# A change to a kernel

A Trainium2 kernel in raw Bass for eight cores. Each change is traced through the code before it is run; then its result is given, and at the end why.

## The inputs

The reference program's inputs, by name, type and shape, before any split over the cores:

~~~text
x: float32 [32, 64, 128]
ctx_1024: float32 [32, 1601, 128]
L0_xattn_Wq: float32 [128, 128]
L0_xattn_bq: float32 [128]
L0_xattn_Wk: float32 [128, 128]
L0_xattn_bk: float32 [128]
L0_xattn_Wv: float32 [128, 128]
L0_xattn_bv: float32 [128]
L0_xattn_Wo: float32 [128, 128]
L0_attn_w_qkv: float32 [128, 384]
L0_attn_b_qkv: float32 [384]
L0_attn_a_q: float32 [8, 16]
L0_attn_b_q: float32 [16, 8]
L0_attn_a_v: float32 [8, 16]
L0_attn_b_v: float32 [16, 8]
L0_attn_w_proj: float32 [128, 128]
L0_attn_b_proj: float32 [128]
L0_ffn_gate_w: float32 [8, 128]
L0_ffn_w1: float32 [8, 512, 128]
L0_ffn_w2: float32 [8, 128, 512]
L0_ffn_w3: float32 [8, 512, 128]
~~~

## The kernel

This version passes the check below. Parts that the changes do not touch are left out, as marked.

~~~python
from contextlib import ExitStack
import concourse.bass as bass
from concourse import mybir
import numpy as np
F32 = mybir.dt.float32
BF16 = mybir.dt.bfloat16
U32 = mybir.dt.uint32
I32 = mybir.dt.int32
ALU = mybir.AluOpType
ACT = mybir.ActivationFunctionType
AX = mybir.AxisListType
CORES = 8
B_ALL, N, C = 32, 64, 128
B = B_ALL // CORES
M = 1601
H, D = 16, 8
T = B * N
TILES = T // 128
PAIRS = H // 2
GROUPS = 2
GP = PAIRS // GROUPS
MT = -(-M // 128)
MPAD = MT * 128
# ... lines 24 to 27 left out
SLOT_STEP = 8
CELL = 64
MAX_ROWS = [6, 7, 14]
CUTS = [(0, 402), (402, 400), (802, 400), (1202, 399)]
NCUT = len(CUTS)
UC = GP * NCUT
# ... lines 34 to 61 stand in the diff
HT = HID // 128
EPS = 1e-5
ROOT_BITS = float(0x5f3759df)
ROOT_STEPS = 3
ROOT_OPS = 2 + 3 * ROOT_STEPS - 1
SCALE = float(D) ** -0.5
# ... lines 68 to 75 stand in the diff
STAGES = ["turn", "q", "k", "v", "s0", "s1", "w0", "w1", "values", "project", "turn again", "gate"]
STAGE = {name: n for n, name in enumerate(STAGES)}
A_FROM = GROUPS * (B // TILES) + 1
# ... lines 79 to 91 left out
BASE = [("WqT0", 128), ("WkT0", 128), ("bq0", 1), ("bk0", 1), ("block_heads", 2)]
# ... lines 93 to 97 left out
    return sum(w for _, w in pack)
def column(pack, name):
    at = 0
# ... lines 101 to 104 left out
INS = {
    "x": (T, C), "ctxT": (B, C, M), "first": (128, width(FIRST)), "base": (128, width(BASE)),
    "cross": (128, width(CROSS)),
    "self": (128, width(SELF)), "lora": (R, width(LORAS)),
    "W1T": (C, EXPERTS, HID), "W3T": (C, EXPERTS, HID), "W2T": (128, EXPERTS, HT, C),
}
def neighbour(b, g, k):
# ... lines 112 to 121 stand in the diff
    u = GROUPS * b + g
    chunks = [(u + 1, n) for n in range(ahead(u + 1), UC)] + [(u + 2, n) for n in range(ahead(u + 2))]
# ... lines 124 to 130 stand in the diff
        for g in range(GROUPS):
            order += [c for c in s1_chunks(b, g) if c]
    return order
S1_NUMBER = {c: n for n, c in enumerate(s1_order())}
def s1_bank(n):
    banks = FIRST_BANKS if n < UC else S1_BANKS
    return banks[n % len(banks)]
def s1_before(n):
    return max((i + 1 for i in range(n) if s1_bank(i) == s1_bank(n)), default=0)
def values_at():
    at, kept = {}, []
    for pair in range(MT * GROUPS * B // 2):
# ... lines 143 to 149 left out
def uses():
    out = [("m", 0, 0)]
    for b in range(B):
        for g in range(GROUPS):
            for s in range(MT):
                if (c := k_at(b, g, s)) is not None:
                    out.append(("k", b + 2, c))
                if g == 1 and s in V_AT and b + 1 < B:
# ... lines 158 to 164 stand in the diff
                out += [("a", 0, STAGE[n]) for n in SHARED if STAGE_AT[n] == MT * (GROUPS * b + g - A_FROM) + s]
# ... lines 166 to 175 stand in the diff
        return where.enter_context(nc.sbuf_tensor(name, shape, dt))
    def sem(name):
        return ctx.enter_context(nc.semaphore(name))
    def wait(eng, s, v):
        if v > 0:
            eng.wait_ge(s, v)
    def unit(b, g):
        return GROUPS * b + g
    def there(b, g=0):
        return 0 <= b < B
# ... lines 186 to 188 left out
        for name, at in STAGE_AT.items():
# ... lines 190 to 200 left out
    with ctx:
        x_all = sb("x_all", [128, TILES, C])
        first = sb("first_sb", [128, width(FIRST)])
        base = sb("base_sb", [128, width(BASE)])
# ... lines 205 to 209 left out
        def of_first(n):
            return first[:, column(FIRST, n)]
# ... lines 212 to 217 left out
        def of_base(n):
            return base[:, column(BASE, n)]
# ... lines 220 to 233 left out
        xnT = sb("xnT", [128, T])
        bo = sb("bo", [128, C])
        mxc = sb("mxc", [128, 2, GP, NCUT])
# ... lines 237 to 242 left out
        lwq = sb("lwq", [128, HG, BLOCKS, 32])
# ... lines 244 to 249 left out
        V2 = sb("V2", [128, B, PAIRS, 32])
# ... lines 251 to 264 left out
        Kpart = sb("Kpart", [128, 2, 3, M], BF16, where=early)
        Krest = sb("Krest", [128, NCUT, CUTS[0][1]], where=early)
        Qst = sb("Qst", [128, PAIRS, T], BF16, where=early)
        Kst = sb("Kst", [128, 2, PAIRS, MPAD], BF16, where=early)
        V = sb("V", [128, 2, MT, PAIRS, 32], where=early)
# ... lines 270 to 284 left out
        ps = ctx.enter_context(nc.psum_tensor("ps", [128, 8, 512], F32))
        psS2 = ps[:, 3:6, :]
        psO = ps[:, 6, :]
        psM = ps[:, 7, :]
        def k_bank(b, c):
            return psM if b >= 2 else ps[:, front_bank("k", b, c), :]
        def v_bank(b, c):
# ... lines 292 to 307 stand in the diff
        made = sem("made")
        warm_made = sem("warm_made")
        qst_made = sem("qst_made")
        nmp_made = sem("nmp_made")
        pads = sem("pads")
        ln_stat = sem("ln_stat")
        ln_std = sem("ln_std")
        root = sem("root")
        ln_tr = sem("ln_tr")
        ln_ev = sem("ln_ev")
        proj = sem("proj")
# ... lines 319 to 324 left out
        q0_proj = sem("q0_proj")
        q0_ev = sem("q0_ev")
        kmid_done = sem("kmid_done")
        kf_done = sem("kf_done")
        khi1_done = sem("khi1_done")
# ... lines 330 to 332 left out
        krest2_done = sem("krest2_done")
        kmid2_done = sem("kmid2_done")
        klo_done = sem("klo_done")
        bank_full = sem("bank_full")
        v_done = sem("v_done")
        s1_done = sem("s1_done")
        max_done = sem("max_done")
# ... lines 340 to 391 left out
        def inverse_deviations(eng, n):
            k = (n - 1) // 2
            y, x, t = (a[:, k:k + 1] for a in (rstd, var_eps, newton))
            done = ROOT_OPS * (n - 1)
            for step in range(ROOT_STEPS):
                eng.wait_ge(root, done + 3 * step + 2)
                eng.tensor_scalar(t, y, y, x, ALU.mult, ALU.mult).then_inc(root, 1)
                eng.wait_ge(root, done + 3 * step + 3)
                eng.tensor_scalar(t, t, -0.5, 1.5, ALU.mult, ALU.add).then_inc(root, 1)
                eng.wait_ge(root, done + 3 * step + 4)
                eng.tensor_tensor(y, y, t, ALU.mult).then_inc(root if step < ROOT_STEPS - 1 else ln_stat, 1)
            eng.wait_ge(ln_stat, 4 * n + 3)
        block = ctx.enter_context(nc.Block())
        @block.sync
        def _(sp):
# ... lines 407 to 419 stand in the diff
                for s in range(SLOTS):
                    sp.dma_start(Qst[s::SLOT_STEP, :, :], qparts[:, Q_PART[s], :]).then_inc(qall_in, 16)
            def k_slots(b, g, parts=(0, 1, 2)):
                for s in range(SLOTS):
                    if K_PART[s] in parts:
                        sp.dma_start(Kst[s::SLOT_STEP, b % 2, GP * g:GP * g + GP, 0:M],
                                     Kpart[group_rows(g), b % 2, K_PART[s], :]).then_inc(kst_in[b % 2][g], 16)
            def k_stack(b):
                sp.wait_ge(klo_done, NCUT * (b + 1))
# ... lines 429 to 438 stand in the diff
            k_slots(0, 0, (2,))
# ... lines 440 to 445 stand in the diff
            sp.wait_ge(klo_done, 2 * NCUT)
            k_slots(1, 0, (2,))
            k_slots(1, 1)
            sp.dma_start(selfw[:], t["self"]).then_inc(self_in, 16)
            sp.dma_start(lora[:], t["lora"]).then_inc(self_in, 16)
            sp.wait_ge(bank_full, 1 + USE["v", 0, NV - 1])
            sp.dma_start(ctx_of[3], t["ctxT"][3]).then_inc(ctx_in[3], 16)
            k_stack(2)
            sp.wait_ge(s2_done, pairs_with(0))
            sp.dma_start(W3T[:], t["W3T"]).then_inc(ffn_in, 16)
            k_stack(3)
            sp.wait_ge(bank_full, 1 + USE["v", 2, NV - 1])
            sp.dma_start(W1T[:], t["W1T"]).then_inc(ffn_in, 16)
            sp.wait_ge(bank_full, 1 + USE["v", B - 1, NV - 1])
            for done in kst_in[0]:
                sp.wait_ge(done, 2 * 16 * SLOTS)
            sp.dma_start(W2T[:], t["W2T"]).then_inc(ffn_in, 16)
            for k in range(TILES):
                sp.wait_ge(y_done, 1 + max(j for j, (e, tiles) in enumerate(JOBS) if k in tiles))
                sp.dma_start(out[128 * k:128 * k + 128], x_all[:, k, :]).then_inc(o_out, 16)
            sp.wait_ge(o_out, 16 * TILES)
        @block.gpsimd
# ... lines 468 to 491 stand in the diff
            def k_high(b, c):
                at, w = CUTS[c]
                n = NCUT * (b - 2) + c
                if c == 0:
                    for done in kst_in[b % 2]:
                        pool.wait_ge(done, 16 * SLOTS)
                pool.wait_ge(kf_done, NCUT * (b - 1) + c + 1)
                high, rest = Kpart[:, b % 2, 0, at:at + w], rest_of(b, c)
                nc.gpsimd.tensor_copy(high, rest).then_inc(khi2_done, 1)
# ... lines 501 to 506 stand in the diff
                pool.wait_ge(den_done, 3 * u + 3)
                nc.gpsimd.tensor_tensor(On[:, g, :], O[:, g, :], den[:, g, :], ALU.mult).then_inc(norm_done, 1)
                pool.wait_ge(norm_done, u + 1)
# ... lines 510 to 520 left out
            def k_rest(b, c):
                at, w = CUTS[c]
                pool.wait_ge(khi1_done, NCUT * b + c + 1)
                rest = rest_of(b, c)
# ... lines 525 to 530 stand in the diff
            k_rest(1, 0)
            for c in range(1, NCUT):
# ... lines 533 to 539 stand in the diff
                p = P2[:, n % 2, :].rearrange("p (a k) -> p a k", k=N)
                nc.gpsimd.tensor_tensor(p, p, den2[:, n % 2, :].unsqueeze(2).broadcast_to((128, 8, N)), ALU.mult)\
                  .then_inc(c_norm, 1)
# ... lines 543 to 553 stand in the diff
                if b == B - 1:
                    for n in range(2):
                        weights(n)
                divide(b, 0)
            divide(B - 1, 1)
# ... lines 559 to 563 left out
        def _(pe):
            mm = nc.tensor.matmul
            def turn_tiles(n, bank):
                pe.wait_ge(ln_stat, 4 * n + 4)
                for k in norm_tiles(n):
                    at = 128 * (k - norm_tiles(n)[0])
                    last = nc.tensor.transpose(bank[:, at:at + 128], xn[:, k, :], ident)
                last.then_inc(ln_tr, 1)
            def bank(kind, b, c):
# ... lines 573 to 579 left out
                if last == "l":
                    read, count = ((lora_ev, 1), (wq2_done, 1), (lora_ev, 7), (lora_ev, 8))[cc]
                    pe.wait_ge(read, count)
# ... lines 583 to 586 left out
            def bank_in_front(kind, b, c):
                before = IN_RING.index((kind, b, c)) - 4
                if before >= 0:
                    last, bb, cc = IN_RING[before]
                    pe.wait_ge({("k", 0): krest0_done, ("k0", 0): k0_done, ("k", 1): kf_done}[last, bb], cc + 1)
# ... lines 592 to 599 stand in the diff
                at, w = CUTS[c]
                if b >= 2:
                    bank("k", b, c)
                else:
                    bank_in_front("k", b, c)
                if b and c == 0:
                    pe.wait_ge(ctx_in[b], 16)
                if b == 0 and c % HC == 0:
                    pe.wait_ge(ctx0_in[c // HC], 16)
                mm(k_bank(b, c)[:, 0:w], of_first("WkT"), ctx_of[b][:, at:at + w], start=True, stop=True)\
                    .then_inc(bank_full, 1)
            def v_chunk(b, c):
                if b:
                    bank("v", b, c)
                    pe.wait_ge(ctx_in[b], 16)
                else:
                    bank_in_front("v", 0, c)
                    if c == 0:
                        pe.wait_ge(cross_in, 16)
                for m in range(VT * c, min(VT * c + VT, MT)):
                    w = 128 if m < MT - 1 else LAST_ROWS
                    last = mm(v_bank(b, c)[0:w, 128 * (m - VT * c):128 * (m - VT * c) + 128],
                              ctx_of[b][:, 128 * m:128 * m + w], of_cross("WvT"), start=True, stop=True)
                last.then_inc(bank_full, 1)
            def first_s1(c):
                at, w = CUTS[c]
                for j in range(GP):
                    number = S1_NUMBER[0, 0, GP * c + j]
                    if j == 0:
                        pe.wait_ge(k0_done, c + 1)
                    if number == 0:
                        pe.wait_ge(q0_done, 1)
                    if number == FIRST_BANKS.index(7):
                        pe.wait_ge(proj_ev, 1)
                    wait(pe, max_done, s1_before(number))
                    block = slice(32 * j, 32 * j + 32)
                    mm(ps[:, s1_bank(number), 0:w], Q0[block, :], K0[block, at:at + w], start=True, stop=True)\
                        .then_inc(s1_done, 1)
            def s1(b, g, n):
                j, c = chunk_of(n)
                at, w = CUTS[c]
# ... lines 641 to 654 stand in the diff
                pe.wait_ge(nm_chain, 5 * unit(b, g) + 5)
                for j in range(GP):
                    swapped = j % 2 if b or g else 0
                    for h in range(2):
                        of = CELL * (h ^ swapped)
                        last = mm(psM[CELL * h:CELL * h + CELL, N * j:N * j + N], nmp[:, g, j, :], identb[:, of:of + CELL],
                                  start=True, stop=True)
# ... lines 662 to 675 stand in the diff
                                rows, at = CELL * h, GP * N * half + N * j
                                last = mm(psS2[k:k + KEYS, (2 * pair + h) % S2_BANKS, at:at + N],
                                          Kst[rows:rows + CELL, b % 2, GP * g + j, 128 * m + k:128 * m + k + KEYS],
                                          Qst[rows:rows + CELL, GP * g + j, N * b:N * b + N], start=True, stop=True)
                last.then_inc(s2_done, 1)
            def av(n):
                b, g, m = tile_of(n)
                if m == 0:
                    pe.wait_ge(v_done, NV * (b + 1))
                    pe.wait_ge(pads, FILLS.index(("V0", "V1")[b % 2]) + 1)
                    wait(pe, o_read, unit(b, g))
# ... lines 687 to 693 left out
            def project_out(b):
                bank("y", b, 0)
                pe.wait_ge(norm_done, unit(b, 1) + 1)
                r = N * (b % 2)
                for g in range(GROUPS):
                    for h in range(2):
                        last = mm(psM[r:r + N, 0:C], On[:, g, N * h:N * h + N], WoP[:, g, h, :],
                                  start=(g == 0 and h == 0), stop=(g == 1 and h == 1))
                last.then_inc(bank_full, 1)
            pe.wait_ge(warm_made, 1)
            for n in range(WARM):
# ... lines 705 to 731 stand in the diff
                    mm(psM[:, 0:128], of_cross("bv"), of_cross("WoT"), start=True, stop=True)
                    pe.wait_ge(self_in, 16 * 2)
                    mm(psM[:, 128:256], of_lora("aqT"), of_lora("bbq"), start=True, stop=True)
                    last = mm(psM[:, 256:384], of_lora("avT"), of_lora("bbv"), start=True, stop=True)
                if part == 1:
                    pe.wait_ge(lora_ev, 4)
                    last = mm(psM, of_self("wqT"), lwq[:].rearrange("p a b c -> p (a b c)"), start=True, stop=True)
# ... lines 739 to 744 left out
                if part == 3:
                    pe.wait_ge(lora_ev, 7)
                    last = mm(psM[:, 0:128], bv2[:], of_self("Wp"), start=True, stop=True)
                last.then_inc(bank_full, 1)
            def step(b, g):
                nxt = neighbour(b, g, 1)
                todo = s1_chunks(b, g)
                for m in range(MT):
# ... lines 753 to 762 stand in the diff
                    if g == 1 and m in V_AT and b + 1 < B:
                        v_chunk(b + 1, V_AT[m])
                    for tile in AV_AT.get(n, ()):
# ... lines 766 to 772 stand in the diff
                    if name := stage_at(late(b, g, m)):
                        stage(0, name)
            def stage(k, name):
                if k == 0 and name in SHARED:
                    bank("a", 0, STAGE[name])
                elif k == 0:
                    before = [n for n in STAGES[:STAGE[name]] if OWN_BANK.get(n) == OWN_BANK[name]]
                    pe.wait_ge(*(a_read(0, before[-1]) if before else (max_done, len(S1_NUMBER))))
                elif STAGE[name] < 2:
                    pe.wait_ge(max_done, len(S1_NUMBER))
                    pe.wait_ge(x1_done, B)
                else:
                    pe.wait_ge(*a_read(k, STAGES[STAGE[name] - 2]))
                to = a_bank(k, name)
# ... lines 787 to 789 left out
                elif name in ("q", "k"):
                    pe.wait_ge(ln_ev, 2 * k + 2)
                    w, done = (Wq2[:], q2_pe) if name == "q" else (of_self("wk"), k2_pe)
# ... lines 793 to 795 left out
                    last.then_inc(done, 1)
                elif name == "v":
                    pe.wait_ge(ln_ev, 2 * k + 2)
# ... lines 799 to 919 left out
        def _(act):
# ... lines 921 to 926 left out
            def evacuate(n, bank):
                act.wait_ge(ln_tr, n + 1)
                nc.scalar.activation(xnT[:, norm_columns(n)], bank[:, 0:128 * len(norm_tiles(n))], ACT.Copy)\
                  .then_inc(ln_ev, 1)
            def first_k_in(c):
                at, w = CUTS[c]
                act.wait_ge(bank_full, USE["k0", 0, c] + 1)
                nc.scalar.activation(K0[:, at:at + w], ps[:, front_bank("k0", 0, c), 0:w], ACT.Identity,
                                     bias=of_base("bk0")).then_inc(k0_done, 1)
            def k_in(b, c):
                at, w = CUTS[c]
                act.wait_ge(bank_full, USE["k", b, c] + 1)
                if b == 0:
                    nc.scalar.activation(Kpart[:, 0, 0, at:at + w], k_bank(0, c)[:, 0:w], ACT.Identity, bias=of_first("bk"))\
                      .then_inc(khi1_done, 1)
                    return
                if b > 1:
                    act.wait_ge(klo_done, NCUT * (b - 1) + c + 1)
                nc.scalar.activation(rest_of(b, c), k_bank(b, c)[:, 0:w], ACT.Identity, bias=of_first("bk"))\
                  .then_inc(kf_done, 1)
            def k_high(c):
                at, w = CUTS[c]
                act.wait_ge(kf_done, c + 1)
                nc.scalar.activation(Kpart[:, 1, 0, at:at + w], rest_of(1, c), ACT.Copy).then_inc(khi1_done, 1)
            def k_middle(b, c):
                at, w = CUTS[c]
                act.wait_ge(krest1_done if b else krest0_done, c + 1)
                nc.scalar.activation(Kpart[:, b, 1, at:at + w], rest_of(b, c), ACT.Copy).then_inc(kmid_done, 1)
            def v_in(b, c):
                n = min(VT, MT - VT * c)
                w = 128 if c < NV - 1 else LAST_ROWS
                act.wait_ge(bank_full, USE["v", b, c] + 1)
                if b >= 2 and c == 0:
                    act.wait_ge(av_done, MT * unit(b - 1, 0))
                nc.scalar.activation(V[0:w, b % 2, VT * c:VT * c + n, :, 0:16],
                                     v_bank(b, c)[0:w, 0:128 * n].rearrange("p (m a k) -> p m a k", a=PAIRS, k=16),
                                     ACT.Copy).then_inc(v_done, 1)
            def exp(n):
                act.wait_ge(s2_done, n // 2 + 1)
                wait(act, av_done, n // 2 * 2 + 2 - P_SLOTS)
                nc.scalar.activation(P[:, n % P_SLOTS, :], psS2[:, n % S2_BANKS, :], ACT.Exp).then_inc(exp_done, 1)
            def read_out(b, g):
                u = unit(b, g)
                act.wait_ge(av_done, MT * u + MT)
                wait(act, norm_done, u - 1)
                nc.scalar.activation(O[:, g, :], psO[:, 0:128], ACT.Copy).then_inc(o_read, 1)
            act.wait_ge(made, 1)
# ... lines 974 to 994 stand in the diff
                    last = nc.scalar.activation(K2[:, a, :], a_bank(k, "k")[:, 128 * a:128 * a + 128], ACT.Identity,
                                                bias=of_self("sbk")[:, a:a + 1])
                last.then_inc(k2_done, 1)
            def read(k, name):
                bank = a_bank(k, name)
# ... lines 1000 to 1009 left out
                elif name in ("w0", "w1") and k:
                    half = int(name == "w1")
                    act.wait_ge(c_tr, 2 * k + half + 1)
                    nc.scalar.activation(P2T[:, half, :], bank, ACT.Copy).then_inc(c_trv, 1)
# ... lines 1014 to 1022 left out
            for b in range(B):
                for g in range(GROUPS):
                    for m in range(MT):
                        prev, nxt = neighbour(b, g, -1), neighbour(b, g, 1)
# ... lines 1027 to 1046 left out
            def gate(n):
                act.wait_ge(h_pe, 2 * n + 1)
                wait(act, h_done, n - 1)
                nc.scalar.activation(sil[:, n % 2, :], ps[:, 1 + n % 2, :], ACT.Tanh, scale=0.5).then_inc(h_sil, 1)
# ... lines 1051 to 1077 left out
        @block.vector
        def _(dve):
            v = nc.vector
# ... lines 1081 to 1087 stand in the diff
                    dve.wait_ge(*((x1_done, 2 * k + 2) if n % 2 else (x2_done, k + 1)))
                for m in norm_tiles(n):
                    last = v.bn_stats(stats[:, m, :], x_all[:, m, :])
                last.then_inc(ln_stat, 1)
                dve.wait_ge(ln_stat, 4 * n + 1)
                for m in norm_tiles(n):
                    last = v.bn_aggr(mv[:, m, :], stats[:, m, :])
                last.then_inc(ln_stat, 1)
                if n:
                    y, x = rstd[:, k:k + 1], var_eps[:, k:k + 1]
                    done = ROOT_OPS * (n - 1)
                    dve.wait_ge(ln_stat, 4 * n + 2)
                    v.tensor_scalar(x, mv[:, k, 1:2], EPS, None, ALU.add).then_inc(root, 1)
                    dve.wait_ge(root, done + 1)
                    v.tensor_scalar(y.bitcast(I32), x.bitcast(I32), -0.5, ROOT_BITS, ALU.mult, ALU.add).then_inc(root, 1)
            def norm_rows(n):
                if n == 0:
                    dve.wait_ge(ln_std, 1)
                    v.reciprocal(rstd[:], std[:]).then_inc(ln_stat, 1)
                dve.wait_ge(ln_stat, 4 * n + 3)
# ... lines 1108 to 1110 left out
                last.then_inc(ln_stat, 1)
# ... lines 1112 to 1115 left out
            def queries():
                dve.wait_ge(proj, 1)
                v.tensor_scalar(qf[:], psM[:, 0:T], of_first("bq"), SCALE, ALU.add, ALU.mult).then_inc(proj_ev, 1)
            def first_queries():
                dve.wait_ge(q0_proj, 1)
                v.tensor_scalar(q0f, ps[:, 0, T:T + N], of_base("bq0"), SCALE, ALU.add, ALU.mult).then_inc(q0_ev, 1)
                dve.wait_ge(q0_ev, 1)
                v.tensor_tensor(Q0.rearrange("p (h q) -> p h q", h=2), q0f.unsqueeze(1).broadcast_to((128, 2, N)),
                                of_base("block_heads").unsqueeze(2).broadcast_to((128, 2, N)), ALU.mult).then_inc(q0_done, 1)
            def k_rest(c):
                at, w = CUTS[c]
# ... lines 1127 to 1136 stand in the diff
                q = Qst[:, GP * g:GP * g + GP, N * b:N * b + N]
                v.tensor_tensor(q, psM[:, 0:GP * N].rearrange("p (j q) -> p j q", j=GP), q, ALU.add).then_inc(max_rows, 1)
            def chunk_max(b, g, n):
                j, c = chunk_of(n)
                number = S1_NUMBER[b, g, n]
# ... lines 1142 to 1147 stand in the diff
                v.tensor_reduce(nmf[:, g, :], mxc[:, g, :, :], AX.X, ALU.max, negate=True).then_inc(nm_chain, 1)
                dve.wait_ge(nm_chain, 5 * u + 1)
                dve.wait_ge(nmp_made, 1)
                v.tensor_copy(nmp[:, g, :, MAX_ROWS[0]], nmf[:, g, :]).then_inc(nm_chain, 1)
                dve.wait_ge(nm_chain, 5 * u + 2)
                v.tensor_tensor(nmf[:, g, :], nmf[:, g, :], nmp[:, g, :, MAX_ROWS[0]], ALU.subtract).then_inc(nm_chain, 1)
                dve.wait_ge(nm_chain, 5 * u + 3)
                v.tensor_copy(nmp[:, g, :, MAX_ROWS[1]], nmf[:, g, :]).then_inc(nm_chain, 1)
                dve.wait_ge(nm_chain, 5 * u + 4)
                v.tensor_tensor(nmp[:, g, :, MAX_ROWS[2]], nmf[:, g, :], nmp[:, g, :, MAX_ROWS[1]], ALU.subtract).then_inc(nm_chain, 1)
            def sums_up(b, g, half):
# ... lines 1159 to 1163 left out
                columns = den[:, g, N * half:N * half + N]
                v.reciprocal(columns, columns).then_inc(den_done, 1)
            def residual(b):
                dve.wait_ge(bank_full, USE["y", b, 0] + 1)
                dve.wait_ge(bo_done, 2)
# ... lines 1169 to 1182 stand in the diff
                dve.wait_ge(bank_full, USE["l", 0, part] + 1)
                if part == 0:
                    v.tensor_copy(bo[:], psM[:, 0:128]).then_inc(bo_done, 1)
                    v.tensor_tensor(lw[:], psM[:, 128:384].rearrange("p (a c) -> p a c", a=2),
# ... lines 1187 to 1195 left out
                    dve.wait_ge(pads, len(FILLS))
                    v.tensor_copy(lwq[:, :, :, 0:D], lw[:, 0, :].rearrange("p (i a d) -> p a i d", i=BLOCKS, d=D))\
                     .then_inc(lora_ev, 1)
                if part == 2:
                    v.tensor_copy(Wv2[:].rearrange("p h (a d) -> p h a d", d=D),
                                  psM[:, 0:128].rearrange("p (a h d) -> p h a d", h=2, d=D)).then_inc(lora_ev, 1)
                    v.tensor_copy(bv2[:], psM[:, 128:256]).then_inc(lora_ev, 1)
                    v.tensor_scalar(SBQ2[:], psM[:, 256:256 + 2 * HG].rearrange("p (a k) -> p a k", k=2)[:, :, 0], SCALE,
                                    None, ALU.mult).then_inc(lora_ev, 1)
                if part == 3:
                    v.tensor_tensor(bo2[:], psM[:, 0:C], of_self("bp"), ALU.add).then_inc(lora_ev, 1)
            def add_bias(k):
                dve.wait_ge(ln_stat, 4 * (2 * k + 1) + 4)
                v.tensor_tensor(x_all[:, k, :], x_all[:, k, :], bo2[:], ALU.add).then_inc(bo_done, 1)
            def read(k, name):
                bank = a_bank(k, name)
# ... lines 1212 to 1216 left out
                elif name in ("s0", "s1"):
# ... lines 1218 to 1224 left out
                    v.tensor_tensor(P2[:, half, :].rearrange("p (a k) -> p a k", k=N), scores,
                                    nm2[:, half, :].unsqueeze(2).broadcast_to((128, 8, N)), ALU.add).then_inc(c_sub, 1)
                elif name in ("w0", "w1") and k == 0:
                    half = int(name == "w1")
                    dve.wait_ge(c_tr, half + 1)
                    v.tensor_copy(P2T[:, half, :], bank).then_inc(c_trv, 1)
                elif name == "turn again" and k == 0:
                    dve.wait_ge(ln_tr, 3)
                    v.tensor_copy(xnT[:, 0:128], bank[:, 0:128]).then_inc(ln_ev, 1)
                elif name == "values" and k == 0:
                    dve.wait_ge(c_av, 1)
                    v.tensor_copy(O2[:].rearrange("p g q -> p (g q)"), bank[:, 0:GROUPS * 128]).then_inc(c_o, 1)
                elif name == "project":
                    dve.wait_ge(c_y, k + 1)
                    dve.wait_ge(bo_done, 3 + k)
                    v.tensor_tensor(x_all[:, k, :], bank[:, 0:C], x_all[:, k, :], ALU.add).then_inc(x2_done, 1)
            def sums(n):
                dve.wait_ge(c_exp, n + 1)
                wait(dve, c_norm, n - 1)
# ... lines 1244 to 1247 left out
            def step(b, g):
                prev, nxt = neighbour(b, g, -1), neighbour(b, g, 1)
                todo = s1_chunks(b, g)
                for m in range(MT):
# ... lines 1252 to 1254 left out
                    for _ in range(s1_at(b, g)[m]):
                        if chunk := todo.pop(0):
                            chunk_max(*chunk)
                            if chunk[2] == UC - 1:
# ... lines 1259 to 1269 stand in the diff
                    for n, at in NORM_AT.items():
                        if at[0] == tile:
                            statistics(n)
# ... lines 1273 to 1281 left out
            def best_two(k):
                done = 10 * k
                dve.wait_ge(g_pe, k + 1)
                v.tensor_copy(gs[:, k, :], a_bank(k, "gate")[:, 0:EXPERTS]).then_inc(g_chain, 1)
                dve.wait_ge(g_chain, done + 1)
                v.max(top[:, k, :], gs[:, k, :]).then_inc(g_chain, 1)
                dve.wait_ge(g_chain, done + 2)
                v.max_index(topi[:, k, :], top[:, k, :], gs[:, k, :]).then_inc(g_chain, 1)
                dve.wait_ge(g_chain, done + 3)
                v.tensor_copy(topf[:, k, :], topi[:, k, :])
                v.tensor_tensor(tw[:, 0, k:k + 1], top[:, k, 1:2], top[:, k, 0:1], ALU.subtract).then_inc(g_chain, 1)
            def combine(k):
                done = 10 * k
                dve.wait_ge(g_exp, k + 1)
                v.tensor_scalar(tw[:, 2, k:k + 1], tw[:, 1, k:k + 1], 1.0, None, ALU.add).then_inc(g_chain, 1)
                dve.wait_ge(g_chain, done + 5)
                v.reciprocal(tw[:, 2, k:k + 1], tw[:, 2, k:k + 1]).then_inc(g_chain, 1)
                dve.wait_ge(g_chain, done + 6)
                v.tensor_tensor(tw[:, 3, k:k + 1], tw[:, 1, k:k + 1], tw[:, 2, k:k + 1], ALU.mult).then_inc(g_chain, 1)
                dve.wait_ge(g_chain, done + 7)
# ... lines 1302 to 1376 left out
def kernel(**inputs):
# ... lines 1378 to 1380 left out
    xa, at, ff = "L0_xattn_", "L0_attn_", "L0_ffn_"
    f = np.float32
    rows = np.arange(128)
# ... lines 1384 to 1401 left out
    parts = {
# ... lines 1403 to 1414 left out
        "gateT": a[ff + "gate_w"].T, "iota": np.tile(np.arange(EXPERTS, dtype=f), (128, 1)),
# ... lines 1416 to 1437 left out
~~~

## The check

Each version is built for the chip and then run in the instruction-level simulator with its race detector on. The run must end, and the outputs must be finite and agree with the reference within bounds. A version can fail by a data race, a semaphore race, a deadlock, NaN or inf, wrong values, a read of memory that it has not written, or a refusal by the build. The simulator fills memory that was never written with NaN and refuses most reads of bytes that still belong to an earlier tile.

## Change 1, to the kernel above

~~~diff
--- before.py
+++ after.py
@@ -34,28 +34,26 @@
 HALVES = 2
 HC = NCUT // HALVES
 HALF = [(CUTS[HC * h][0], sum(w for _, w in CUTS[HC * h:HC * h + HC])) for h in range(HALVES)]
-S1_AT = [[2, 0, 2, 0, 2, 0, 2, 0, 2, 0, 2, 0, 4], [0, 4, 0, 2, 0, 2, 0, 2, 0, 2, 0, 4, 0]]
-S1_AT_FIRST = [[4, 0, 2, 0, 4, 0, 4, 0, 2, 0, 0, 0, 0], [0, 4, 0, 4, 0, 4, 0, 4, 0, 2, 0, 2, 0],
-               [4, 0, 2, 0, 4, 0, 2, 0, 2, 0, 2, 0, 4]]
-S1_AHEAD = {1: 0, 2: 0, 3: 4}
-M_AT = 9
-M_AT_FIRST = 11
+S1_AT = [[0, 0, 3, 0, 3, 0, 3, 0, 3, 0, 4, 0, 0], [0, 3, 0, 3, 0, 3, 0, 4, 0, 3, 0, 2, 0],
+         [3, 0, 3, 0, 3, 0, 3, 0, 2, 0, 2, 0, 2], [0, 3, 0, 3, 0, 3, 0, 3, 0, 3, 0, 3, 0],
+         [3, 0, 3, 0, 2, 0, 2, 0, 3, 0, 2, 0, 3], [0, 3, 0, 3, 0, 2, 0, 3, 0, 2, 0, 3, 0],
+         [3, 0, 2, 0, 2, 0, 2, 0, 2, 0, 2, 0, 3], [0] * MT]
+S1_AHEAD = {1: 0, 2: 0, 3: 2, 4: 4, 5: 6}
+M_AT = [11, 12, 11, 10, 9, 9, 9]
 K_AT = {(0, 0): 0, (0, 3): 1, (0, 6): 2, (1, 0): 3}
-KMID_AT = {(0, 3): 0, (0, 6): 1, (0, 9): 2, (1, 3): 3}
-K_AT_FIRST = {(0, 3): 0, (0, 6): 1, (0, 9): 2, (1, 0): 3}
-KMID_AT_FIRST = {(0, 6): 0, (0, 9): 1, (0, 12): 2, (1, 3): 3}
-K1_MID_AT = {1: 2, 2: 3}
+K_AT_FIRST = {(0, 5): 0, (0, 7): 1, (0, 9): 2, (1, 0): 3}
+K1_MID_AT = {0: 0, 1: 1, 2: 2, 3: 3}
 V_AT = {1: 0, 3: 1, 5: 2, 7: 3}
-L_AT = {(0, 1, 10): 0, (1, 1, 10): 1, (1, 1, 12): 2, (2, 0, 2): 3}
-SUMS_AT = {6: 0, 8: 1}
+L_AT = {(0, 1, 10): 0, (1, 1, 12): 1, (2, 0, 2): 2, (2, 0, 4): 3}
+SUMS_AT = {5: 0, 6: 1}
 S2_BANKS = 3
-FIRST_BANKS = [0, 1, 2, 7]
+FIRST_BANKS = [0, 1, 6, 7]
 S1_BANKS = [0, 1, 2]
 AV_LAG = 2
 P_SLOTS = 8
 READ_OUT_AT = [3, 4]
 KEYS = 64
-Y_AT = 11
+Y_AT = [None, 9, 11, 11]
 VT = 4
 NV = -(-MT // VT)
 EXPERTS, HID = 8, 512
@@ -68,8 +66,8 @@
 LORA = 2.0
 R = 16
 BLOCKS = 4
-FILLS = ["pad", "V0", "V1", "lwq", "V2"]
-WARM = 40
+FILLS = ["V0", "V1", "lwq", "V2"]
+WARM = 64
 ONES_TWICE = 1.0019378662109375
 HG = H // BLOCKS
 SUM_ROWS = [16 + n % 16 for n in range(32)]
@@ -112,10 +110,8 @@
     return divmod(GROUPS * b + g + k, GROUPS)
 def k_at(b, g, m):
     return (K_AT if b else K_AT_FIRST).get((g, m)) if b + 2 < B else None
-def k_middle_at(b, g, m):
-    return (KMID_AT if b else KMID_AT_FIRST).get((g, m)) if b + 2 < B else None
 def m_at(b, g):
-    return M_AT if b or g else M_AT_FIRST
+    return M_AT[GROUPS * b + g] if GROUPS * b + g < len(M_AT) else None
 def ahead(u):
     return S1_AHEAD.get(u, UC // 2)
 def s1_chunks(b, g):
@@ -124,7 +120,7 @@
     return [(*divmod(v, GROUPS), n) if v < GROUPS * B else None for v, n in chunks]
 def s1_at(b, g):
     u = GROUPS * b + g
-    return S1_AT_FIRST[u] if u < len(S1_AT_FIRST) else S1_AT[g]
+    return S1_AT[u]
 def s1_order():
     order = [(0, 0, n) for n in range(UC)]
     for b in range(B):
@@ -158,7 +154,7 @@
                     out.append(("v", b + 1, V_AT[s]))
                 if s == m_at(b, g) and (g == 0 or b + 1 < B):
                     out.append(("m", b + g, 1 - g))
-                if g == 0 and s == Y_AT and b:
+                if g == 0 and s == Y_AT[b]:
                     out.append(("y", b - 1, 0))
                 if (b, g, s) in L_AT:
                     out.append(("l", 0, L_AT[b, g, s]))
@@ -166,10 +162,11 @@
     out.append(("y", B - 1, 0))
     return out
 ORDER = uses()
-IN_RING = [(kind, b, c) for kind, b in (("k", 0), ("k0", 0), ("k", 1), ("v", 0)) for c in range(NCUT)]
-USE = {u: n for n, u in enumerate(IN_RING + [u for u in ORDER if u[0] != "a" and u not in IN_RING])}
+IN_RING = [("k0", 0, 0), ("k", 0, 0), ("k", 0, 1), ("k0", 0, 1), ("k", 0, 2), ("k", 0, 3), ("k0", 0, 2), ("k0", 0, 3)]
+IN_RING += [("k", 1, c) for c in range(NCUT)] + [("v", 0, c) for c in range(NV)]
+USE = {u: n for n, u in enumerate(IN_RING[:-1] + [("m", 0, 0), IN_RING[-1]] + [u for u in ORDER[1:] if u[0] != "a"])}
 def front_bank(kind, b, c):
-    return 3 + IN_RING.index((kind, b, c)) % 4
+    return 2 + IN_RING.index((kind, b, c)) % 4
 def perceiver(nc, t, out):
     ctx = ExitStack()
     def sb(name, shape, dt=F32, where=ctx):
@@ -292,16 +289,16 @@
             return psM if b else ps[:, front_bank("v", b, c), :]
         def rest_of(b, c):
             return (Krest if b else Krest0)[:, c, 0:CUTS[c][1]]
-        def ones_of(g):
-            return Kst[:, 0, GP * g:GP * g + GP, :].rearrange("p j m -> p (j m)").bitcast(F32)
+        def ones_of(n, g):
+            return Kst[:, n, GP * g:GP * g + GP, :].rearrange("p j m -> p (j m)").bitcast(F32)
         x_in = sem("x_in")
         first_in = sem("first_in")
         base_in = sem("base_in")
         cross_in = sem("cross_in")
         self_in = sem("self_in")
         ffn_in = sem("ffn_in")
-        ones_in = sem("ones_in")
-        ones_made = [sem(f"ones_made{g}") for g in range(GROUPS)]
+        ones_made = sem("ones_made")
+        ones_made2 = sem("ones_made2")
         ident_made = sem("ident_made")
         ctx0_in = [sem(f"ctx0_in{h}") for h in range(HALVES)]
         ctx_in = [sem(f"ctx_in{n}") for n in range(B)]
@@ -407,13 +404,10 @@
             sp.dma_start(x_all[:], t["x"].rearrange("(n p) c -> p n c", p=128)).then_inc(x_in, 16)
             for h, (at, w) in enumerate(HALF):
                 sp.dma_start(ctx_of[0][:, at:at + w], t["ctxT"][0, :, at:at + w]).then_inc(ctx0_in[h], 16)
-            sp.dma_start(base[:], t["base"]).then_inc(base_in, 16)
+                if h == 0:
+                    sp.dma_start(base[:], t["base"]).then_inc(base_in, 16)
             sp.dma_start(ctx_of[1], t["ctxT"][1]).then_inc(ctx_in[1], 16)
             sp.dma_start(cross[:], t["cross"]).then_inc(cross_in, 16)
-            for done in ones_made:
-                sp.wait_ge(done, 1)
-            for row in MAX_ROWS[:2]:
-                sp.dma_start(Kst[row::SLOT_STEP, 1, :, :], Kst[row::SLOT_STEP, 0, :, :]).then_inc(ones_in, 16)
             def group_rows(g):
                 return slice(C // GROUPS * g, C // GROUPS * (g + 1))
             def q_slots():
@@ -429,10 +423,12 @@
                 for g in range(GROUPS):
                     sp.wait_ge(s2_done, pairs_with(unit(b - 2, g)))
                     k_slots(b, g)
-            sp.wait_ge(khi1_done, NCUT)
-            k_slots(0, 0, (0,))
             sp.wait_ge(split, 4)
             q_slots()
+            sp.wait_ge(khi1_done, NCUT)
+            sp.wait_ge(ones_made, 1)
+            sp.wait_ge(ones_made2, 1)
+            k_slots(0, 0, (0,))
             sp.wait_ge(kmid_done, NCUT)
             k_slots(0, 0, (1,))
             sp.wait_ge(klo_done, NCUT)
@@ -440,6 +436,7 @@
             k_slots(0, 1)
             sp.dma_start(ctx_of[2], t["ctxT"][2]).then_inc(ctx_in[2], 16)
             sp.wait_ge(khi1_done, 2 * NCUT)
+            sp.wait_ge(ones_made2, 1 + GROUPS)
             k_slots(1, 0, (0,))
             sp.wait_ge(kmid_done, 2 * NCUT)
             k_slots(1, 0, (1,))
@@ -468,24 +465,28 @@
         def _(pool):
             def fill(name):
                 rows, value = {
-                    "pad": (Kst[:, 1, :, M:MPAD], 1.0), "V0": (V[:, 0, :, :, 16:32], 1.0), "V1": (V[:, 1, :, :, 16:32], 1.0),
+                    "V0": (V[:, 0, :, :, 16:32], 1.0), "V1": (V[:, 1, :, :, 16:32], 1.0),
                     "lwq": (lwq[:].rearrange("p a b c -> p (a b c)"), 0.0),
                     "V2": (V2[:].rearrange("p a b c -> p (a b c)"), 0.0),
                 }[name]
                 nc.gpsimd.memset(rows, value).then_inc(pads, 1)
                 pool.wait_ge(pads, FILLS.index(name) + 1)
-            fill("pad")
-            nc.gpsimd.memset(ones_of(1), ONES_TWICE).then_inc(ones_made[1], 1)
-            pool.wait_ge(ones_made[1], 1)
-            nc.gpsimd.memset(Qst[:].rearrange("p j t -> p (j t)").bitcast(F32), 0.0).then_inc(qst_made, 1)
-            pool.wait_ge(qst_made, 1)
+            def ones(n, g, count):
+                nc.gpsimd.memset(ones_of(n, g), ONES_TWICE).then_inc(ones_made2, 1)
+                pool.wait_ge(ones_made2, count)
+            ones(0, 1, 1)
             pool.wait_ge(first_in, 16)
             nc.gpsimd.tensor_copy(identb[:], ident).then_inc(ident_made, 1)
             pool.wait_ge(ident_made, 1)
+            nc.gpsimd.memset(Qst[:].rearrange("p j t -> p (j t)").bitcast(F32), 0.0).then_inc(qst_made, 1)
+            pool.wait_ge(qst_made, 1)
+            pool.wait_ge(ln_stat, 4)
+            ones(1, 0, 2)
             def k_low(b, c):
                 at, w = CUTS[c]
                 n = NCUT * b + c
-                pool.wait_ge(*((kmid_done, n + 1) if b < 2 else (kmid2_done, n + 1 - 2 * NCUT)))
+                if b < 2:
+                    pool.wait_ge(kmid_done, n + 1)
                 nc.gpsimd.tensor_tensor(Kpart[:, b % 2, 2, at:at + w], rest_of(b, c),
                                         Kpart[:, b % 2, 1, at:at + w], ALU.subtract).then_inc(klo_done, 1)
                 pool.wait_ge(klo_done, n + 1)
@@ -501,6 +502,8 @@
                 pool.wait_ge(khi2_done, n + 1)
                 nc.gpsimd.tensor_tensor(rest, rest, high, ALU.subtract).then_inc(krest2_done, 1)
                 pool.wait_ge(krest2_done, n + 1)
+                nc.gpsimd.tensor_copy(Kpart[:, b % 2, 1, at:at + w], rest).then_inc(kmid2_done, 1)
+                pool.wait_ge(kmid2_done, n + 1)
             def divide(b, g):
                 u = unit(b, g)
                 wait(pool, x1_done, b)
@@ -525,6 +528,7 @@
                 nc.gpsimd.tensor_tensor(rest, rest, Kpart[:, b, 0, at:at + w], ALU.subtract).then_inc(krest1_done, 1)
                 pool.wait_ge(krest1_done, c + 1)
             query_parts()
+            ones(1, 1, 3)
             for c in range(NCUT):
                 k_low(0, c)
             fill("V0")
@@ -533,7 +537,7 @@
                 k_rest(1, c)
                 k_low(1, c - 1)
             k_low(1, NCUT - 1)
-            for name in FILLS[2:]:
+            for name in FILLS[1:]:
                 fill(name)
             def weights(n):
                 pool.wait_ge(c_sum, 2 * n + 2)
@@ -543,11 +547,10 @@
                 pool.wait_ge(c_norm, n + 1)
             for b in range(B):
                 for c in range(NCUT):
+                    if c == HC and b:
+                        divide(b - 1, 1)
                     if b + 2 < B:
                         k_high(b + 2, c)
-                    if c == HC - 1 and b:
-                        divide(b - 1, 1)
-                    if b + 2 < B:
                         k_low(b + 2, c)
                 if b == B // TILES:
                     inverse_deviations(pool, 1)
@@ -592,8 +595,8 @@
             def first_k_chunk(c):
                 at, w = CUTS[c]
                 bank_in_front("k0", 0, c)
-                if c == 0:
-                    pe.wait_ge(base_in, 16)
+                if c % HC == 0:
+                    pe.wait_ge(ctx0_in[c // HC], 16)
                 mm(ps[:, front_bank("k0", 0, c), 0:w], of_base("WkT0"), ctx_of[0][:, at:at + w],
                    start=True, stop=True).then_inc(bank_full, 1)
             def k_chunk(b, c):
@@ -641,14 +644,13 @@
                 number = S1_NUMBER[b, g, n]
                 if n == 0:
                     pe.wait_ge(kst_in[b % 2][g], 16 * SLOTS * (b // 2 + 1))
-                wait(pe, max_done, s1_before(number + 1))
-                for k in range(2):
-                    pair = GP * g + j + k
-                    for h in range(2):
-                        rows, to = CELL * h, CELL * (h ^ k)
-                        last = mm(ps[to:to + CELL, s1_bank(number + k), 0:w], Qst[rows:rows + CELL, pair, N * b:N * b + N],
-                                  Kst[rows:rows + CELL, b % 2, pair, at:at + w], start=True, stop=True)
-                    last.then_inc(s1_done, 1)
+                wait(pe, max_done, s1_before(number))
+                pair = GP * g + j
+                for h in range(2):
+                    rows, to = CELL * h, CELL * (h ^ j % 2)
+                    last = mm(ps[to:to + CELL, s1_bank(number), 0:w], Qst[rows:rows + CELL, pair, N * b:N * b + N],
+                              Kst[rows:rows + CELL, b % 2, pair, at:at + w], start=True, stop=True)
+                last.then_inc(s1_done, 1)
             def max_to_rows(b, g):
                 if b or g:
                     bank("m", b, g)
@@ -662,14 +664,14 @@
                 last.then_inc(bank_full, 1)
             def s2(pair):
                 wait(pe, exp_done, 2 * pair - 1)
+                if pair < 2:
+                    pe.wait_ge(v_done, NV - 1 + pair)
                 for half in range(2):
                     b, g, m = tile_of(2 * pair + half)
                     if m == 0:
                         pe.wait_ge(max_rows, unit(b, g) + 1)
                         if b == 0:
                             pe.wait_ge(kst_in[0][g], 16 * SLOTS)
-                        if unit(b, g) == 0:
-                            pe.wait_ge(v_done, NV)
                     for j in range(GP):
                         for k in range(0, 128, KEYS):
                             for h in range(2):
@@ -705,27 +707,33 @@
                 mm(ps[:, 2, 0:128], warm[:], warm[:], start=True, stop=True)
             pe.wait_ge(first_in, 16)
             turn_tiles(0, ps[:, 0, :])
+            turn_tiles(0, ps[:, 0, :])
+            pe.wait_ge(ln_ev, 1)
+            pe.wait_ge(base_in, 16)
+            mm(ps[:, 0, T:T + N], of_base("WqT0"), xnT[:, 0:N], start=True, stop=True).then_inc(q0_proj, 1)
+            mm(psM[:, 0:T], of_first("WqT"), xnT[:], start=True, stop=True).then_inc(proj, 1)
+            first_k_chunk(0)
             k_chunk(0, 0)
             k_chunk(0, 1)
-            pe.wait_ge(ln_ev, 1)
-            mm(psM[:, 0:T], of_first("WqT"), xnT[:], start=True, stop=True).then_inc(proj, 1)
-            pe.wait_ge(base_in, 16)
-            mm(ps[:, 0, T:T + N], of_base("WqT0"), xnT[:, 0:N], start=True, stop=True).then_inc(q0_proj, 1)
+            first_s1(0)
+            first_k_chunk(1)
             k_chunk(0, 2)
             k_chunk(0, 3)
-            first_k_chunk(0)
-            for c in range(1, NCUT):
-                first_k_chunk(c)
-                first_s1(c - 1)
-            first_s1(NCUT - 1)
-            for c in range(NCUT):
-                k_chunk(1, c)
-            for c in range(NV):
+            first_s1(1)
+            first_k_chunk(2)
+            first_k_chunk(3)
+            first_s1(2)
+            k_chunk(1, 0)
+            k_chunk(1, 1)
+            first_s1(3)
+            k_chunk(1, 2)
+            k_chunk(1, 3)
+            for c in range(NV - 1):
                 v_chunk(0, c)
             pe.wait_ge(ident_made, 1)
             max_to_rows(0, 0)
+            v_chunk(0, NV - 1)
             pe.wait_ge(qall_in, 16 * SLOTS)
-            pe.wait_ge(ones_in, 16 * 2)
             def into_projections(part):
                 bank("l", 0, part)
                 if part == 0:
@@ -753,10 +761,8 @@
                     n = MT * unit(b, g) + m
                     if n % 2 == 0:
                         s2(n // 2)
-                    for _ in range(s1_at(b, g)[m] // 2):
-                        chunk = todo[0]
-                        todo = todo[2:]
-                        if chunk:
+                    for _ in range(s1_at(b, g)[m]):
+                        if chunk := todo.pop(0):
                             s1(*chunk)
                     if (c := k_at(b, g, m)) is not None:
                         k_chunk(b + 2, c)
@@ -766,7 +772,7 @@
                         av(tile)
                     if m == m_at(b, g) and there(*nxt):
                         max_to_rows(*nxt)
-                    if g == 0 and m == Y_AT and b:
+                    if g == 0 and m == Y_AT[b]:
                         project_out(b - 1)
                     if (b, g, m) in L_AT:
                         into_projections(L_AT[b, g, m])
@@ -974,21 +980,28 @@
             load_table(ACT.Sqrt, 0)
             deviations()
             load_table(ACT.Exp, 1)
+            evacuate(0, ps[:, 0, :])
+            act.wait_ge(base_in, 16)
+            first_k_in(0)
             k_in(0, 0)
-            evacuate(0, ps[:, 0, :])
-            for c in range(1, NCUT):
-                k_in(0, c)
-            act.wait_ge(base_in, 16)
-            for c in range(NCUT):
+            k_in(0, 1)
+            first_k_in(1)
+            k_middle(0, 0)
+            k_in(0, 2)
+            k_in(0, 3)
+            k_middle(0, 1)
+            for c in range(HC, NCUT):
                 first_k_in(c)
                 k_middle(0, c)
-            for c in range(NCUT):
+            k_in(1, 0)
+            k_in(1, 1)
+            k_high(0)
+            k_high(1)
+            for c in range(HC, NCUT):
                 k_in(1, c)
                 k_high(c)
             for c in range(NV):
                 v_in(0, c)
-                if c < 2:
-                    k_middle(1, c)
             def keys(k, tiles):
                 act.wait_ge(k2_pe, k + 1)
                 for a in tiles:
@@ -1081,7 +1094,7 @@
             v.memset(warm[:], 0.0).then_inc(warm_made, 1)
             v.memset(eps[:], EPS).then_inc(made, 1)
             v.memset(nmp[:].rearrange("p g j k -> p (g j k)").bitcast(F32), 0.0).then_inc(nmp_made, 1)
-            v.memset(ones_of(0), ONES_TWICE).then_inc(ones_made[0], 1)
+            v.memset(ones_of(0, 0), ONES_TWICE).then_inc(ones_made, 1)
             def statistics(n):
                 if n:
                     k = (n - 1) // 2
@@ -1127,10 +1140,6 @@
                 dve.wait_ge(khi1_done, c + 1)
                 v.scalar_tensor_tensor(rest_of(0, c), k_bank(0, c)[:, 0:w], of_first("bk"), Kpart[:, 0, 0, at:at + w],
                                        ALU.add, ALU.subtract).then_inc(krest0_done, 1)
-            def k_middle(b, c):
-                at, w = CUTS[c]
-                dve.wait_ge(krest2_done, NCUT * (b - 2) + c + 1)
-                v.tensor_copy(Kpart[:, b % 2, 1, at:at + w], rest_of(b, c)).then_inc(kmid2_done, 1)
             def rows(b, g):
                 dve.wait_ge(bank_full, USE["m", b, g] + 1)
                 dve.wait_ge(qall_in, 16 * SLOTS)
@@ -1142,6 +1151,13 @@
                 dve.wait_ge(s1_done, number + 1)
                 v.tensor_reduce(mxc[:, g, j, c:c + 1], ps[:, s1_bank(number), 0:CUTS[c][1]], AX.X, ALU.max)\
                  .then_inc(max_done, 1)
+            def first_max(c):
+                for j in range(0, GP, 2):
+                    number = S1_NUMBER[0, 0, GP * c + j]
+                    bank = s1_bank(number)
+                    dve.wait_ge(s1_done, number + 2)
+                    v.tensor_reduce(mxc[:, 0, j:j + 2, c], ps[:, bank:bank + 2, 0:CUTS[c][1]], AX.X, ALU.max)\
+                     .then_inc(max_done, 2)
             def split_max(b, g):
                 u = unit(b, g)
                 dve.wait_ge(max_done, S1_NUMBER[b, g, UC - 1] + 1)
@@ -1169,14 +1185,15 @@
                 r = N * (b % 2)
                 x = x_all[r:r + N, b // 2, :]
                 v.tensor_tensor(x, psM[r:r + N, 0:C], x, ALU.add).then_inc(x1_done, 1)
+            first_queries()
+            queries()
             k_rest(0)
-            queries()
             k_rest(1)
-            first_queries()
-            for c in range(HC, NCUT):
-                k_rest(c)
-            for n in range(UC):
-                chunk_max(0, 0, n)
+            first_max(0)
+            k_rest(2)
+            k_rest(3)
+            for c in range(1, NCUT):
+                first_max(c)
             split_max(0, 0)
             rows(0, 0)
             def into_projections(part):
@@ -1259,11 +1276,9 @@
                                 split_max(*chunk[:2])
                     if m in SUMS_AT and there(*prev):
                         sums_up(*prev, SUMS_AT[m])
-                    if m == m_at(b, g) + 1 and there(*nxt):
+                    if there(*nxt) and m == min(m_at(b, g) + 1, MT - 1):
                         rows(*nxt)
-                    if (c := k_middle_at(b, g, m)) is not None:
-                        k_middle(b + 2, c)
-                    if g == 0 and m == Y_AT + 1 and b:
+                    if g == 0 and b and m == Y_AT[b] + 1:
                         residual(b - 1)
                     if L_AT.get((b, g, m), 1) != 1:
                         into_projections(L_AT[b, g, m])
~~~

### Trace

**1. Hunks in order.**
- Schedule tables (`S1_AT`, `S1_AHEAD`, `M_AT`, `L_AT`, `SUMS_AT`, `Y_AT`); `FIRST_BANKS` becomes [0, 1, 6, 7].
- `FILLS` loses "pad"; `WARM` becomes 64.
- Key middles for b >= 2 move from Vector to GpSimd (`kmid2_done`).
- `IN_RING`, `USE` and `front_bank` are renumbered; front banks are 2 to 5.
- `ones_of(n, g)` gains a buffer index; `ones_made` and `ones_made2` replace the DMA copies of the ones rows.
- SP order: `base` after the first half of ctx, `q_slots` before `k_slots(0, 0, (0,))`.
- GpSimd: ones fills, `k_high`, moved `divide`.
- TensorE: `s1` handles one chunk, `s2` waits differently, the prologue is reordered and holds a second `turn_tiles(0, ps[:, 0, :])`.
- ScalarE: `evacuate(0)` comes first, the k order is new.
- Vector: `first_max`, a new prologue, `rows` timing.

**2. Tables.** GP = 4, NCUT = 4, UC = 16. Unit 0 needs 16 + 0 chunks, and its row sums to 16. Unit 1 needs 16 + 2 = 18: 3+3+3+4+3+2 = 18. Unit 2 needs 14 + 4 = 18 and has 18. Unit 3 needs 12 + 6 = 18: six threes. Unit 4 needs 10 + 8 = 18: 3+3+2+2+3+2+3 = 18. Units 5 and 6 need 16 each and have 16. No `todo.pop(0)` meets an empty list.

**3. Ring and `USE`.** Do the ring numbers follow TensorE's issue order? Issue: k0/0, k/0, k/1, k0/1, k/2, k/3, k0/2, k0/3, k(1) 0 to 3, v 0 to 2, the "m" rows, v 3. `USE` is built from `IN_RING[:-1] + [("m", 0, 0), IN_RING[-1]]`, the same sequence. Banks are 2, 3, 4, 5, then again. k/2 (index 4) waits for index 0, `k0_done >= 1`; k/3 waits for `krest0_done >= 1`; k0/3 (index 7) for `k0_done >= 2`; k(1)/0 for `krest0_done >= 3`. Each names the last reader of its bank.

**4. First scores.** Numbers 0 to 3 go to banks 0, 1, 6, 7. Number 3 equals `FIRST_BANKS.index(7)` and waits for `proj_ev`, so bank 7 has been read. `first_max(0)` reads banks 0:2 after `s1_done >= 2`, and 6:8 after 4, adding 2 each time. Number 4 waits for `max_done >= 1`, met only by the increment of 2 from the reader of banks 0 and 1. Number 6 waits for 3, met at 4. A cycle? `first_s1(0)` needs `k0_done` 1 and `q0_done`; Vector's `first_queries()` stands first, and ScalarE's first key read needs only the projection. None closes.

**5. `s2` against the v banks.** v 0 to 3 lie in banks 2 to 5. Pair 0 writes banks 3 and 4, holding v 1 and v 2: `v_done >= 3`. Pair 1 reaches bank 5, holding v 3: `v_done >= 4`. `pe.wait_ge(v_done, NV - 1 + pair)` gives exactly those counts.

**6. Ones.** `Kst` buffer 0 is filled by Vector (group 0) and GpSimd (group 1). SP waits for `ones_made` 1 and `ones_made2` 1 before `k_slots(0, 0, (0,))`. Buffer 1 takes counts 2 and 3; SP waits for `1 + GROUPS` = 3. The fills cover columns M to MPAD as well, so the removed "pad" fill leaves no unwritten bytes.

**7. GpSimd keys.** `k_high` now ends with the copy of the middle and `pool.wait_ge(kmid2_done, n + 1)`; the removed wait in `k_low` for b >= 2 is thereby replaced on the same queue.

**8. The doubled transpose.** TensorE now runs:
`turn_tiles(0, ps[:, 0, :])`
`turn_tiles(0, ps[:, 0, :])`
`pe.wait_ge(ln_ev, 1)`
Each call waits for `ln_stat >= 4`, writes `bank[:, at:at + 128]` for the tiles of norm 0, and adds 1 to `ln_tr`. The first call takes `ln_tr` from 0 to 1, the second from 1 to 2. The reader on ScalarE is `evacuate(0, ps[:, 0, :])`, with `act.wait_ge(ln_tr, n + 1)`, that is `ln_tr >= 1`. Does anything hold the second call until the read ends? Its only wait is `ln_stat >= 4`, already met. `ln_ev` is waited for only after it. Does anything hold the read until the second call ends? The wait is for 1, which the first call meets. ScalarE's preceding `deviations()` and table load come before that wait and do not depend on the second call. So TensorE's write and ScalarE's read of bank 0, same partitions and same columns, have no order. Equal data does not help: the Trainium skill's PSUM page makes a TensorE write beside a ScalarE read in one bank and quadrant a collision that can return wrong data.

**9. Could the second call stand in for a removed one?** The old prologue had one call and the diff removes none. Later counts still assume one increment per norm: `evacuate(n)` waits for n + 1, and "turn again" has `dve.wait_ge(ln_tr, 3)` with `turn_tiles` numbered by norm. With the extra increment, norm 1's wait for 2 is met before norm 1 is transposed, and the wait for 3 is met by norm 1's increment. The reader that waits for 3 can start before its transpose, which is a second unordered pair and could also give wrong values. Some stage lines are left out, but step 8 does not need them.

**10. Rest.** `rows` at `min(m_at + 1, MT - 1)` handles `M_AT` 12 within MT = 13. For the removed `ones_in` waits, the fill waits on SP stand in, since `kst_in` follows them.

**11. Weighing.** The ring, bank, table and fill changes hold. The fault met first is the unordered rewrite of PSUM bank 0 by the second `turn_tiles(0, ...)` against ScalarE's evacuation. It lies in the prologue and has no ordering on any schedule; the shifted `ln_tr` count follows later. The forecast is a data race.

Verdict before the run: it fails with a data race (chance of passing: 4 in 100).

### Result

The version failed with a data race.

~~~text
PsumBankConflict: PSUM bank conflict (core 0): Activation READ(ps) and the earlier PE WRITE(ps) both use PSUM bank 0, partitions 0-31, and nothing orders them: the earlier instruction is PE instruction #68 and engine Activation is only synchronized with PE instructions through #66.
Prior Instruction I-461 :  PE Matmult out=[dt.float32@ps_set+128:[[4096, 128], [1, 128]]] in=[dt.float32@first_sb_set:[[386, 128], [1, 128]], dt.float32@xn_set+128:[[256, 128], [1, 128]]] start_tensor_calc=True stop_tensor_calc=True is_transpose=True tile_size=(128, 128) tile_position=(0, 0)  update:S[ln_tr]++1
Current Instruction I-3835 : ACT Activation wait:S[ln_tr]>=1 out=[dt.float32@xnT_set:[[256, 128], [1, 256]]] in=[dt.float32@ps_set:[[4096, 128], [1, 256]], 0, 1, 0] func=ActivationFunctionType.Copy  update:S[ln_ev]++1
~~~

## Trying a fix

Step 8 found this fault. PE instruction #68, the `Matmult` that updates `ln_tr`, closes the added second `turn_tiles(0, ps[:, 0, :])`; the `Activation` waiting for `ln_tr` >= 1 is ordered only through #66, the first call's end. The repeat has to go, which also restores one `ln_tr` count per norm.

~~~diff
--- before.py
+++ after.py
@@ -707,5 +707,4 @@
                 mm(ps[:, 2, 0:128], warm[:], warm[:], start=True, stop=True)
             pe.wait_ge(first_in, 16)
-            turn_tiles(0, ps[:, 0, :])
             turn_tiles(0, ps[:, 0, :])
             pe.wait_ge(ln_ev, 1)
~~~

With one call left, `ln_tr` >= 1 covers both transposes of norm 0, and the next TensorE write to bank 0 waits for `ln_ev`. The later waits for 2 and 3 again match norms 1 and 2. The patch adds no count and no space. The remaining risk is a second fault in the large schedule change, such as a `USE` number or a wait in a left-out line; the printed banks, tables and waits agree when recounted. Chance of passing: 93 in 100.

The patched version deadlocked.

~~~text
DeadlockException: Deadlock detected!
simulate(): machine quiescent with 46 timeline(s) still parked — deadlock:
  core 0 I-121: parked on SemWait { wait: SyncWait { sync_type: semaphore, id: 145, ant_name: Some("klo_done"), wait_mode: sem_ge_imm, wait_value: Some(16), wait_reg: None }, receive_overhead_ns: 0 }
  core 0 I-1611: parked on DeviceAcquire { device: Engine { engine: PE, component: WAIT_STAGE }, role: OTHER, parts: DeviceParts { mask: 65535, mode: 0 } }
  core 0 I-1611: parked on SemWait { wait: SyncWait { sync_type: semaphore, id: 151, ant_name: Some("max_rows"), wait_mode: sem_ge_imm, wait_value: Some(4), wait_reg: None }, receive_overhead_ns: 29 }
  core 0 I-1612: parked on DeviceAcquire { device: Engine { engine: PE, component: WAIT_STAGE }, role: OTHER, parts: DeviceParts { mask: 65535, mode: 0 } }
[cut]
~~~

### A second try, on top of the first

The first fault is gone; its cause and patch held. A second fault now shows, which step 10's look at M_AT missed. The lines naming I-1611 give `max_rows` 4: TensorE is parked in `s2` before unit 3's first tile. Unit 2 starts at tile 26, so at its m = 12, n is 38 and `s2(19)` takes tiles 38 and 39; tile 39 is unit 3's m = 0 and needs `rows(1, 1)`. M_AT[2] = 11 puts `rows` at Vector's m = 12, behind two `chunk_max` calls. TensorE issues their scores only after `s2(19)`: a cycle. SP's `klo_done` 16 likely follows, since key chunk (3, 3) belongs to unit 3. The message is cut. `rows` must precede Vector's m = 12. Unit 0 has no chunk there, units 4 and 6 run `rows` at 10; odd units' last tile begins no straddling pair.

~~~diff
--- before.py
+++ after.py
@@ -40,5 +40,5 @@
          [3, 0, 2, 0, 2, 0, 2, 0, 2, 0, 2, 0, 3], [0] * MT]
 S1_AHEAD = {1: 0, 2: 0, 3: 2, 4: 4, 5: 6}
-M_AT = [11, 12, 11, 10, 9, 9, 9]
+M_AT = [11, 12, 10, 10, 9, 9, 9]
 K_AT = {(0, 0): 0, (0, 3): 1, (0, 6): 2, (1, 0): 3}
 K_AT_FIRST = {(0, 5): 0, (0, 7): 1, (0, 9): 2, (1, 0): 3}
~~~

`max_to_rows(1, 1)` moves to m = 10 and `rows` to 11. Unit 3's scores are all issued by m = 8, so `split_max` is done. `project_out(0)` stands at 9, and `residual(0)` at Vector's m = 10 frees bank 7 before `rows`. `USE` follows `m_at`, and no other user of the bank lies at 10 to 12. No count or space changes. The risk left is a third fault in later units, where the stage lines are left out. Chance of passing: 88 in 100.

The patched version passed the check.

The run confirms both patches together; the patched version was not run on a chip. They cure both faults: one transpose call again gives one count, and unit 3's rows come before the scores of m = 12. Given up are the repeated call and slot 11 in M_AT[2]. Try 1's "the printed banks, tables and waits agree when recounted" is false: M_AT[2] = 11 clashed with `S1_AT[2][12]` = 2. Unit 0 still runs `rows` at m = 12, safe while its entry there is 0.

## Why change 1 failed

The rule of the race is in the message and in the Trainium skill's PSUM page: two engines on one bank and quadrant need an order. Before the change a single call stood there. `ln_tr` at `n + 1` covered all of its writes, and TensorE rewrote bank 0 only after `ln_ev`.

The deadlock has another rule: an engine runs its queue in order, so a wait may not need work that its own queue holds behind it, even by way of another engine. In an even unit, `s2` at m = 12 already needs the next unit's rows. If Vector's `rows` stands at m = 12 too, no `chunk_max` of that step may stand before it. Before the change, units after the first had `M_AT` = 9 and so `rows` at 10, while unit 0 had `rows` at 12 and no chunk in that step.

On hardware the repeated call would be at risk if the accesses overlap: that page gives `PSUM_COLLISION`, status 1004 and wrong data for colliding reads. Equal data in both calls does not prevent that.

The trace in hindsight. The verdict before the run was right, and step 8 decided it. The message confirms that pair.

Step 9 named a second effect, the count shifted by one for later norms. By the printed lines the extra increment does shift it, but whether other waits cover the later readers rests partly on left-out stage lines, and no run shows it. In the patched version the count agrees with `n + 1` again.

The trace missed the deadlock. Step 2 recounted the sums of the tables, and step 10 tested only that `min(m_at + 1, MT - 1)` stays within MT. Neither compared the step of `rows` with the chunks of the same step and with the pair that reaches into the next unit. Step 11's "The ring, bank, table and fill changes hold" is therefore false for the tables: M_AT[2] = 11 does not hold beside unit 2's row of `S1_AT`.

The pass lets the ring, front banks, ones fills and `s2` waits of steps 3 to 7 stand as the change wrote them, though no run tested one of these hunks alone.

To carry over. When a prologue gains a repeated call that writes a PSUM bank and increments a counting semaphore, check that the two are ordered one way or the other: either the bank's reader waits for the repeated call's count, or the repeated call waits for the reader. Any later rewrite has to be ordered after the reader too, as by such a wait ahead of it on its queue. Then recount the later waits on that semaphore. When schedule tables change, right sums are not enough: for each step, list the order of work on both engines, and look for a wait at its start that needs work which the other engine does only after something issued later in that step.
